# A change to a kernel

A Trainium2 kernel in raw Bass. Each change is traced through the code before it is run; then its result is given, and at the end why.

## The inputs

The reference program's inputs, by name, type and shape:

~~~text
x: float32 [4, 512, 128]
ctx_1024: float32 [4, 77, 128]
L0_attn_W_qkv: float32 [384, 128]
L0_attn_W_o: float32 [128, 128]
L0_xattn_Wq: float32 [128, 128]
L0_xattn_bq: float32 [128]
L0_xattn_Wk: float32 [128, 128]
L0_xattn_bk: float32 [128]
L0_xattn_Wv: float32 [128, 128]
L0_xattn_bv: float32 [128]
L0_xattn_Wo: float32 [128, 128]
L0_xattn_bo: float32 [128]
L0_ffn_Wg: float32 [128, 8]
L0_ffn_W1: float32 [8, 128, 512]
L0_ffn_b1: float32 [8, 512]
L0_ffn_W2: float32 [8, 512, 128]
L0_ffn_b2: float32 [8, 128]
~~~

## The kernel

This version passes the check below. Parts that the changes do not touch are left out, as marked.

~~~python
from contextlib import ExitStack
import math
import numpy as np
import concourse.bass as bass
from concourse import mybir
ALU = mybir.AluOpType
ACT = mybir.ActivationFunctionType
X_AXIS = mybir.AxisListType.X
F32 = mybir.dt.float32
BF16 = mybir.dt.bfloat16
U32 = mybir.dt.uint32
P = 128
B, S, D = 4, 512, 128
H, HD = 16, 8
C = 77
NT = S // P
G = 4
NG = H // G
E, HID, CAP = 8, 512, 256
NC = HID // P
SCALE = HD ** -0.5
EPS = 1e-5
MASKED = -1e30
DROPPED = 8192.0
ROW = D + 2
Q_PARTS = (0, 0, 0, 1, 1, 2)
K_PARTS = (0, 1, 2, 0, 1, 0)
NR = HD * len(Q_PARTS)
ALIBI_ROW = NR
MAX_ROW = 96
SCORE_ROWS = 96
UNITS = {"s": 10, "x": 4}
PAIRS = {"s": 5, "x": 2}
VALUES = {"s": 4, "x": 1}
def _s(g, b):
    return ("s", g, b)
def _x(g, b):
    return ("x", g, b)
def _residual(kind, b, *steps):
    return dict(zip(((kind + "_ot", b), (kind + "_oproj", b), ("root", kind, b), ("norm", kind, b)), steps))
CLEARS = 6
OPENING = dict(
    steps=[(None, [_s(0, 0)]), (None, [_s(1, 0)]),
           (_s(0, 0), [_s(2, 0)]), (_s(1, 0), [_s(3, 0)]), (_s(2, 0), [_s(0, 1)]), (_s(3, 0), [_s(1, 1)]),
           (_s(0, 1), [_s(2, 1)]), (_s(1, 1), [_s(3, 1)]), (_s(2, 1), []), (_s(3, 1), [_x(0, 0), _x(1, 0)])],
    rest={
        **{("load_s", g, 1): (3 + g, 0.05) for g in range(NG)}, ("load_v", 1): (6, 0.1),
        **{("clear", k): (k + 2, 0.97) for k in range(CLEARS)},
        ("q_proj", 2): (3, 0.4), ("k_proj", 2): (3, 0.5), ("v_proj", 2): (3, 0.6), ("qk_split", 0, 2): (4, 0.3), ("qk_split", 1, 2): (4, 0.6), ("qk_store", 2): (5, 0.1),
        ("q_proj", 3): (6, 0.4), ("k_proj", 3): (6, 0.5), ("v_proj", 3): (6, 0.6), ("qk_split", 0, 3): (6, 0.8), ("qk_split", 1, 3): (6, 0.99), ("qk_store", 3): (7, 0.3),
        **_residual("s", 0, (7, 0.35), (7, 0.55), (7, 0.7), (7, 0.8)),
        ("s_x1t", 0): (8, 0.1), ("s_xq", 0): (8, 0.35), ("xq_split", 0): (8, 0.5), ("xq_store", 0): (8, 0.7), ("load_x", 0): (8, 0.9),
        ("bias", 0): (9, 0.9), ("max",) + _x(0, 0): (9, 1.1),
    })
LOOP = dict(
    before=[_s(2, 1), _s(3, 1)],
    steps=[(_x(0, 0), [_x(2, 0), _x(3, 0)]), (_x(1, 0), [_s(0, 2)]), (_x(2, 0), [_s(1, 2)]), (_x(3, 0), [_s(2, 2)]),
           (_s(0, 2), [_s(3, 2)]), (_s(1, 2), []), (_s(2, 2), [_x(0, 1)]), (_s(3, 2), [_x(1, 1)])],
    rest={
        ("max",) + _x(1, 0): (0, 0.25),
        **{("load_s", g, 2): (0, 0.1) for g in range(NG)}, ("load_v", 2): (0, 0.12),
        **_residual("s", 1, (1, 0.5), (2, 0.1), (2, 0.3), (2, 0.5)),
        ("s_x1t", 1): (2, 0.95), ("s_xq", 1): (3, 0.3), ("xq_split", 1): (3, 0.4), ("xq_store", 1): (3, 0.9), ("load_x", 1): (5, 0.3),
        **_residual("x", 0, (5, 0.5), (6, 0.1), (6, 0.3), (6, 0.45)),
        ("pay", 0): (6, 0.5), ("bias", 1): (6, 0.55), ("x_x2t", 0): (6, 0.8),
        ("x_logit", 0): (7, 0.1), ("gate_exp", 0): (7, 0.2), ("pick", 0): (7, 0.4), ("x_count", 0): (7, 0.85), ("send", 0): (7, 1.1),
    })
LOAD_AT = (0, 1, 2, 3, 6, 7, 8, 9)
CLOSING = dict(
    before=[_s(2, 1), _s(3, 1)],
    steps=[(_x(0, 0), [_x(2, 0), _x(3, 0)]), (_x(1, 0), []), (_x(2, 0), []), (_x(3, 0), []), (None, []),
           (None, [_x(0, 1), _x(1, 1)]), (_x(0, 1), [_x(2, 1)]), (_x(1, 1), [_x(3, 1)]), (_x(2, 1), []), (_x(3, 1), []),
           (None, []), (None, [])],
    rest={
        **{("load_expert", e): (LOAD_AT[e], 0.6) for e in range(E)},
        ("max",) + _x(1, 0): (0, 0.25),
        **_residual("s", 1, (1, 0.5), (2, 0.1), (2, 0.3), (2, 0.5)),
        ("s_x1t", 1): (3, 0.2), ("s_xq", 1): (3, 0.3), ("xq_split", 1): (3, 0.4), ("xq_store", 1): (4, 0.5), ("load_x", 1): (4, 0.9),
        **_residual("x", 0, (5, 0.2), (5, 0.25), (5, 0.3), (5, 0.35)),
        ("pay", 0): (5, 0.4), ("bias", 1): (5, 0.4), ("max",) + _x(0, 1): (5, 1.1),
        ("x_x2t", 0): (6, 0.8),
        ("x_logit", 0): (7, 0.4), ("gate_exp", 0): (7, 0.5), ("pick", 0): (7, 0.6), ("x_count", 0): (8, 0.5), ("send", 0): (8, 0.9),
        **_residual("x", 1, (11, 0.2), (11, 0.25), (11, 0.3), (11, 0.35)),
        ("pay", 1): (11, 0.4), ("x_x2t", 1): (11, 0.4),
        ("x_logit", 1): (11, 0.5), ("gate_exp", 1): (11, 0.6), ("pick", 1): (11, 0.7), ("x_count", 1): (11, 0.8), ("send", 1): (11, 0.9),
    })
PHASES = (OPENING, LOOP, CLOSING)
MISC = ("out", "max", "q_proj", "k_proj", "v_proj", "s_ot", "s_oproj", "s_x1t", "s_xq",
        "x_ot", "x_oproj", "x_x2t", "x_logit", "x_count")
def _events(phase):
    steps, rest, before = phase["steps"], phase["rest"], phase.get("before", [None, None])
    exps = before + [exp for exp, _ in steps]
    events = []
    for j, (exp, maxes) in enumerate(steps):
        items = [(place, 3, what) for what, (step, place) in rest.items() if step == j]
        last, older = exps[j + 1], exps[j]
        if exp:
            n = PAIRS[exp[0]]
            items += [(u / n if j or phase is OPENING else 0.9 + u / n / 100, 0, ("pair", exp, u)) for u in range(n)]
        units = [("unit", group, u) for group in maxes for u in range(UNITS[group[0]])]
        items += [((k + 1) / len(units), 1, unit) for k, unit in enumerate(units)]
        items += [(1.01, 1, ("split",) + group) for group in maxes]
        if last:
            pieces = VALUES[last[0]]
            items += [((p + 0.6) / pieces, 2, ("values", last, p)) for p in range(pieces)]
            items.append((1.02, 2, ("take",) + last))
        if older:
            items.append((0.12, 2, ("out",) + older))
        if j:
            items += [(0.25, 2, ("max",) + group) for group in steps[j - 1][1] if ("max",) + group not in rest]
        events += [what for _, _, what in sorted(items, key=lambda i: i[:2])]
    return events
EVENTS = [_events(phase) for phase in PHASES]
class Plan:
    def __init__(self):
        self.at, self.total = [], []
        for events in EVENTS:
            at, n = {}, {"unit": 0, "pair": 0, "misc": 0, "values": 0, "turn": 0}
            for what in events:
                buffer = "misc" if what[0] in MISC else what[0]
                if buffer in n and not (buffer == "values" and what[2]):
                    at[what] = n[buffer]
                    n[buffer] += 1
                if what[0] == "out":
                    at["turn", what] = n["turn"]
                    n["turn"] += 1
            self.at.append(at)
            self.total.append(n)
    def before(self, phase, it, what, more=0):
        buffer = "misc" if what[0] in MISC else what[0]
        n = [t[buffer] for t in self.total]
        here = self.at[phase][what] + more
        return (here, it * n[1] + (n[0] + here) if phase == 1 else None, n[0] + (B - 2) * n[1] + here)[phase]
    def turn(self, phase, it, what):
        return self.before(phase, it, ("turn", what))
    def half(self, phase, what):
        assert all(t[what[0]] % 2 == 0 for t in self.total)
        return self.at[phase][what] % 2
    def batch(self, phase, it, b):
        return (b, it + b if phase == 1 else None, B - 2 + b)[phase]
def decoder(nc, a, out):
    plan = Plan()
    with ExitStack() as ctx:
        def sb(name, shape, dt=F32):
            return ctx.enter_context(nc.sbuf_tensor(name, shape, dt))
        def sem(name):
            return ctx.enter_context(nc.semaphore(name))
        def dram(name, shape, dt=F32):
            return nc.dram_tensor(name, shape, dt, kind="Internal").ap()
        q_d = dram("q_stack_d", (B, H, NR, S), BF16)
        k_d = dram("k_stack_d", (B, H, NR, S), BF16)
        v_d = dram("v_d", (B, P, NT * D))
        xq_d = dram("xq_stack_d", (H, NR, S), BF16)
        xk_d = dram("xk_stack_d", (H, NR, B * C), BF16)
        vx_d = dram("vx_d", (B, C, H * 32))
        x2_d = dram("x2_d", (B * S, D))
        slots_d = dram("slots_d", (E * CAP, ROW))
# ... lines 158 to 177 left out
        v_tok = sb("v_tok", [P, NT, D])
        negmax = sb("negmax", [P, NG, G, NT])
        nm_parts = sb("nm_parts", [P, NG, 3, G * NT], BF16)
        nm_rows = sb("nm_rows", [3 * G * NT, NG, P], BF16)
        u_sb = sb("u_sb", [P, 2, S])
        rsum = sb("rsum", [P, 2, NT, G])
# ... lines 184 to 211 left out
        x2_t = sb("x2_t", [P, S])
        pay = sb("pay", [P, 2, NT, ROW])
        logit = sb("logit", [P, NT, E])
        prob = sb("prob", [P, NT, E])
        stat4 = sb("stat4", [P, 8, NT])
        pick = sb("pick", [P, NT, E])
        hot = sb("hot", [P, 2, NT, E])
        hotb = sb("hotb", [P, 2, NT, E], BF16)
# ... lines 220 to 242 left out
        p_unit = [ctx.enter_context(nc.psum_tensor(f"p_unit{i}", [P, S], F32)) for i in range(2)]
        p_pair = [ctx.enter_context(nc.psum_tensor(f"p_pair{i}", [P, 2 * S], F32)) for i in range(2)]
        p_out = ctx.enter_context(nc.psum_tensor("p_out", [P, S], F32))
        p_misc = ctx.enter_context(nc.psum_tensor("p_misc", [P, S], F32))
# ... lines 247 to 253 left out
        high_done = sem("high_done")
        qk_split = sem("qk_split")
        parts_out = [sem(f"parts_out{b}") for b in range(B)]
        ctx_filled, ctx_read = sem("ctx_filled"), sem("ctx_read")
        ctx_split = sem("ctx_split")
        ctx_out = sem("ctx_out")
        stack_in = {k: [sem(f"stack_in_{k}{g}") for g in range(NG)] for k in "sx"}
        xkv_in = sem("xkv_in")
        tok_in = sem("tok_in")
# ... lines 263 to 270 left out
        nm_step = {k: sem(f"nm_step_{k}") for k in "sx"}
        max_in = {k: [sem(f"max_in_{k}{g}") for g in range(NG)] for k in "sx"}
        norm_step = {k: sem(f"norm_step_{k}") for k in "sx"}
        ln_step = {k: sem(f"ln_step_{k}") for k in "sx"}
        ln_pow = {k: sem(f"ln_pow_{k}") for k in "sx"}
        ln_done = {k: sem(f"ln_done_{k}") for k in "sx"}
        bias_added = sem("bias_added")
        xq_split = sem("xq_split")
        xq_out = sem("xq_out")
        route_step = sem("route_step")
# ... lines 281 to 283 left out
        sent = sem("sent")
        slots_in = [sem(f"slots_in{k}") for k in range(NG)]
        we_in = [sem(f"we_in{e}") for e in range(E)]
        xs_filled, xs_read = sem("xs_filled"), sem("xs_read")
# ... lines 288 to 302 left out
        SPLITS = 4
        LN_STEPS = 3
        HOT_STEP = 16
        PICK_STEP = 19
        ROUTE_STEPS = 31
        MASKS = PAIRS["s"]
        ALL_FILLED = 3
        CONSTS = ((wx[:], a["wx_t"]), (ctx_t[:], a["ctx_t"]), (b_col[:], a["b_col"]),
# ... lines 311 to 314 left out
        def pair_parts(kind, u):
            if kind == "x":
                return [(2 * u + i, 0, i * S) for i in range(2)]
            if u < 2:
                return [(2 * u + i, 0, i * S) for i in range(2)]
            if u < 4:
                return [(2 * (u - 2) + i, t, i * S + at) for i in range(2) for t, at in ((3, 0), (1, P))]
            return [(i, 2, i * 2 * P) for i in range(4)]
        def prob_place(i, t):
            for u in range(PAIRS["s"]):
                for head, tile, at in pair_parts("s", u):
                    if (head, tile) == (i, t):
                        return u, at
        def hold(engine, sem, value):
            engine.wait_ge(sem, value)
            if not isinstance(value, int):
                engine.sem_inc(held, 1)
        def load_stacks(sp, g, b):
            for stack, src in ((stack_q["s"], q_d), (stack_k["s"], k_d)):
                sp.dma_start(stack[0:NR, G * g:G * g + G, :],
                             src[b, G * g:G * g + G].rearrange("h r s -> r h s")).then_inc(stack_in["s"][g], 16)
        def store_parts(sp, b, parts, order):
            for which in order:
                for n in range(6):
                    sp.dma_start((q_d, k_d)[which][b, :, HD * n:HD * (n + 1), :],
                                 parts[:, (Q_PARTS, K_PARTS)[which][n], which, :]).then_inc(parts_out[b], 16)
        def split(engine, E, src, parts, sem, base):
            E.tensor_copy(parts[0], src).then_inc(sem, 1)
            hold(engine, sem, base + 1)
            E.tensor_tensor(src, src, parts[0], ALU.subtract).then_inc(sem, 1)
            hold(engine, sem, base + 2)
            E.tensor_copy(parts[1], src).then_inc(sem, 1)
            hold(engine, sem, base + 3)
            E.tensor_tensor(parts[2], src, parts[1], ALU.subtract).then_inc(sem, 1)
        def phases(engine, body):
            body(0, None)
            with engine.Fori(0, B - 2) as i:
                body(1, i)
            body(2, None)
        @block.sync
        def _(sp):
# ... lines 356 to 368 left out
            hold(sp, parts_out[0], 16 * 12)
            for g in range(NG):
                load_stacks(sp, g, 0)
            hold(sp, qk_split, 6)
            store_parts(sp, 1, qk_parts, range(2))
            hold(sp, v_read, 2)
# ... lines 375 to 381 left out
            def body(phase, it):
                at = lambda what, more=0: plan.before(phase, it, what, more)
                for what in EVENTS[phase]:
                    name, b = what[0], plan.batch(phase, it, what[-1] if isinstance(what[-1], int) else 0)
                    if name == "max":
                        kind, g = what[1:3]
                        hold(sp, misc_read, at(what, 1))
                        sp.dma_start(stack_q[kind][MAX_ROW:MAX_ROW + 3, G * g:G * g + G, :].rearrange("c h (t q) -> c (h t) q", q=P),
                                     nm_rows[:, g, :]).then_inc(max_in[kind][g], 16)
                    if name == "load_s":
                        g = what[1]
                        if phase == 0:
                            if g == 0:
                                hold(sp, parts_out[1], 16 * 13)
                            hold(sp, pair_read, at(("pair", _s(g, 0), PAIRS["s"] - 1), 1))
                        elif g == 0:
                            hold(sp, pair_read, at(("pair", _x(0, 0), 0)))
                            for done in parts_out[2:]:
                                hold(sp, done, 16 * 13)
                        load_stacks(sp, g, b)
                    if name == "load_v":
                        hold(sp, v_put, NG * b)
                        sp.dma_start(v_tok[:].rearrange("p t d -> p (t d)"), v_d[b]).then_inc(vtok_in, 16)
                    if name == "qk_store":
                        hold(sp, qk_split, 6 * b)
                        store_parts(sp, b, qk_parts, range(2))
                        hold(sp, misc_read, at(("v_proj", what[1]), 1))
                        sp.dma_start(v_d[b], v_stage[:]).then_inc(parts_out[b], 16)
                    if name == "s_oproj" and phase < 2:
                        hold(sp, misc_read, at(what, 1))
                        sp.dma_start(x_tok[:], a["x"][bass.ds((b + 1) * S, S), :].rearrange("(t p) d -> p t d", p=P)).then_inc(tok_in, 16)
                    if name == "xq_store":
                        hold(sp, xq_split, 3 * (b + 1))
                        for n in range(6):
                            sp.dma_start(xq_d[:, HD * n:HD * (n + 1), :], xq_parts[:, Q_PARTS[n], :]).then_inc(xq_out, 16)
                    if name == "load_x":
                        if phase == 0:
                            hold(sp, ctx_out, 16 * 7)
                            hold(sp, x_ready, 3)
                            sp.dma_start(stack_k["x"][MAX_ROW:MAX_ROW + 3, :, 0:C], a["c_ones"][:, :, 0:C]).then_inc(rows_in, 16)
                        else:
                            hold(sp, pv_done["x"], NG * b)
                        sp.dma_start(stack_k["x"][0:NR, :, 0:C],
                                     xk_d[:, :, bass.ds(b * C, C)].rearrange("h r c -> r h c")).then_inc(xkv_in, 16)
                        sp.dma_start(v_x[0:C].rearrange("c h n -> c (h n)"), vx_d[b]).then_inc(xkv_in, 16)
                        hold(sp, xq_out, 16 * 6 * (b + 1))
                        for g in range(NG):
                            sp.dma_start(stack_q["x"][0:NR, G * g:G * g + G, :],
                                         xq_d[G * g:G * g + G].rearrange("h r s -> r h s")).then_inc(stack_in["x"][g], 16)
                    if name == "load_expert":
                        e = what[1]
                        if e == 0:
                            hold(sp, pair_read, at(("pair", _x(0, 0), 0)))
                            sp.dma_start(b1[:], a["b1"]).then_inc(we_in[0], 16)
                            sp.dma_start(b2[:], a["b2"].partition_broadcast(P)).then_inc(we_in[0], 16)
                        sp.dma_start(w1[:, e, :], a["w1"][e]).then_inc(we_in[e], 16)
                        sp.dma_start(w2[:, e, :], a["w2"][e]).then_inc(we_in[e], 16)
                    if name == "pay":
                        hold(sp, ln_done["x"], b + 1)
                        sp.dma_start(x2_d[bass.ds(b * S, S), :].rearrange("(t p) d -> p t d", p=P),
                                     pay[:, 0, :, 0:D]).then_inc(x2_out, 16)
            phases(sp, body)
            hold(sp, sent, 16 * CLEARS + 16 * 2 * NT * B)
            for k in range(NG):
                sp.dma_start(xs[:, 2 * k:2 * k + 2].rearrange("p e t c -> p (e t) c"),
                             slots_d[2 * k * CAP:2 * (k + 1) * CAP, :].rearrange("(t p) c -> p t c", p=P)).then_inc(slots_in[k], 16)
            rows = lambda t, k, b: t[(k * B + b) * S:(k * B + b + 1) * S, :].rearrange("(t p) d -> p t d", p=P)
            hold(sp, x2_out, 16 * B)
            hold(sp, pv_done["x"], NG * B)
            for b in range(B):
                sp.dma_start(fin[0][:, b], rows(x2_d, 0, b)).then_inc(x2_in, 16)
# ... lines 453 to 461 left out
        def _(pe):
            def mm(dst, lhs, rhs, start=True, stop=True):
                return nc.tensor.matmul(dst, lhs, rhs, start=start, stop=stop)
            pe.wait_ge(w_in, 16)
            for b in range(2):
# ... lines 467 to 472 left out
                last.then_inc(proj_filled, 1)
            pe.wait_ge(consts_in, 16 * len(CONSTS))
            mm(p_misc[:, 0:B * C], wx[:, 1, :], ctx_t[:]).then_inc(ctx_filled, 1)
            for b in range(B):
# ... lines 477 to 483 left out
            pe.wait_ge(rows_in, 48)
            def unit(phase, it, what):
                _, (kind, g, rel), u = what
                n = plan.before(phase, it, what)
                if u == 0:
                    need = plan.batch(phase, it, rel) + 1
                    pe.wait_ge(stack_in[kind][g], (32 if kind == "s" else 16) * need)
                    if kind == "x":
                        pe.wait_ge(xkv_in, 32 * need)
                        if phase == 0:
                            pe.wait_ge(rows_in, 64)
                if not (phase == 0 and n < 2):
                    pe.wait_ge(unit_read, n - 1)
                bank = p_unit[plan.half(phase, what)]
                sq, sk = stack_q[kind], stack_k[kind]
                if kind == "x":
                    for i in range(G):
                        last = mm(bank[:, i * C:(i + 1) * C], sq[0:SCORE_ROWS, G * g + i, u * P:(u + 1) * P],
                                  sk[0:SCORE_ROWS, G * g + i, 0:C])
                else:
                    if u < 4:
                        parts = [(u, 3, 0)]
                    elif u < 8:
                        parts = [(u - 4, 2, 0), (u - 4, 0, 3 * P)]
                    else:
                        parts = [(2 * (u - 8), 1, 0), (2 * (u - 8) + 1, 1, 2 * P)]
                    for i, t, at in parts:
                        keys = (t + 1) * P
                        mm(bank[:, at:at + keys], sq[0:SCORE_ROWS, G * g + i, t * P:(t + 1) * P],
                           sk[0:SCORE_ROWS, G * g + i, 0:keys], stop=False)
                        last = mm(bank[:, at + t * P:at + keys], identb[:], causal[:], start=False)
                last.then_inc(unit_filled, 1)
            def pair(phase, it, what):
                _, (kind, g, rel), u = what
                n = plan.before(phase, it, what)
                if u == 0:
                    pe.wait_ge(max_in[kind][g], 16 * (plan.batch(phase, it, rel) + 1))
                if not (phase == 0 and n < 2):
                    pe.wait_ge(pair_read, n - 1)
                bank = p_pair[plan.half(phase, what)]
                sq, sk = stack_q[kind], stack_k[kind]
                for i, t, at in pair_parts(kind, u):
                    h = G * g + i
                    last = mm(bank[:, at:at + (S - t * P)], sk[:, h, t * P:(t + 1) * P], sq[:, h, t * P:S])
                last.then_inc(pair_filled, 1)
            def values(phase, it, what):
                _, (kind, g, rel), piece = what
                done = NG * plan.batch(phase, it, rel) + g
                if piece == 0:
                    if kind == "s":
                        pe.wait_ge(v_put, done + 1)
                    n = plan.before(phase, it, what)
                    if not (phase == 0 and n == 0):
                        pe.wait_ge(out_read, n)
                pr = probs[kind][:, g % 2]
                if kind == "x":
                    pe.wait_ge(pair_read, plan.before(phase, it, ("pair", what[1], PAIRS["x"] - 1), 1))
                    for i in range(G):
                        last = mm(p_out[32 * i:32 * i + 32, :], v_x[:, G * g + i, :],
                                  pr[:, i // 2, (i % 2) * S:(i % 2 + 1) * S])
                    last.then_inc(pv_done[kind], 1)
                    return
                t, pairs = ((0, 2), (1, 4), (3, 4), (2, 5))[piece]
                pe.wait_ge(masked, PAIRS["s"] * done + pairs)
                for i in range(G):
                    u, at = prob_place(i, t)
                    last = mm(p_out[32 * i:32 * i + 32, t * P:S], v_s[:, t, G * g + i, :],
                              pr[:, u, at:at + S - t * P], start=(piece == 0), stop=(piece == 3))
                if piece == 3:
                    last.then_inc(pv_done[kind], 1)
            def body(phase, it):
                for what in EVENTS[phase]:
                    name = what[0]
                    if name in ("unit", "pair", "values"):
                        {"unit": unit, "pair": pair, "values": values}[name](phase, it, what)
                    if name not in MISC:
                        continue
                    b = plan.batch(phase, it, what[-1])
                    n = plan.before(phase, it, what)
                    if not (phase == 0 and n == 0):
                        pe.wait_ge(misc_read, n)
                    if name == "out":
                        kind, g = what[1:3]
                        pe.wait_ge(out_read, plan.turn(phase, it, what) + 1)
                        for t in range(NT):
                            last = nc.tensor.transpose(p_misc[:, t * P:(t + 1) * P], u_sb[:, g % 2, t * P:(t + 1) * P], ident[:])
                    if name == "max":
                        kind, g = what[1:3]
                        hold(pe, nm_step[kind], SPLITS * (NG * b + g + 1))
                        last = nc.tensor.transpose(p_misc[0:3 * G * NT, 0:P // 2].bitcast(BF16),
                                                   nm_parts[:, g, :, :].rearrange("p c n -> p (c n)"), identb[:])
                    if name in ("q_proj", "k_proj"):
                        if name == "q_proj":
                            pe.wait_ge(xt_in[b], 16)
                        last = mm(p_misc[:], w_qkv[:, int(name == "k_proj"), :], x_t[:, b * S:(b + 1) * S])
                    if name == "v_proj":
                        for t in range(NT):
# ... lines 581 to 609 left out
            def tokens(e):
                if e % 2 == 0:
                    pe.wait_ge(slots_in[e // 2], 16)
                if e >= 2:
                    pe.wait_ge(xs_read, e - 1)
                for t in range(2):
                    last = nc.tensor.transpose(p_unit[e % 2][:, t * P:(t + 1) * P], xs[:, e, t, 0:D], ident[:])
                last.then_inc(xs_filled, 1)
            def hidden(e):
                pe.wait_ge(xs_read, e + 1)
                pe.wait_ge(we_in[e], 64 if e == 0 else 32)
                if e >= 2:
                    pe.wait_ge(h_done, NC * (e - 1))
                for c in range(NC):
                    mm(p_pair[e % 2][:, c * CAP:(c + 1) * CAP], w1[:, e, c * P:(c + 1) * P], xs_t[:, e, :]).then_inc(h_filled, 1)
            def result(e):
                bank = (p_out, p_misc)[e % 2]
                pe.wait_ge(h_done, NC * (e + 1))
                if e >= 2:
                    pe.wait_ge(y_step, 2 * (e - 2) + 1)
                for t in range(2):
                    for c in range(NC):
                        last = mm(bank[:, t * D:(t + 1) * D], h_t[:, e % 2, c, t * P:(t + 1) * P], w2[:, e, c * D:(c + 1) * D],
                                  start=(c == 0), stop=(c == NC - 1))
                last.then_inc(y_filled, 1)
            pe.wait_ge(misc_read, plan.before(2, None, ("x_count", 1), 1))
            tokens(0)
            tokens(1)
# ... lines 638 to 645 left out
        def _(act):
            for b in range(2):
                act.wait_ge(proj_filled, 3 * b + 1)
                nc.scalar.mul((qk_first if b == 0 else qk)[:, 0, :], p_pair[b][:, 0:S], SCALE).then_inc(q_read, 1)
                act.wait_ge(proj_filled, 3 * b + 2)
                nc.scalar.copy((qk_first if b == 0 else qk)[:, 1, :], p_pair[b][:, S:2 * S]).then_inc(k_read, 1)
                if b:
                    act.wait_ge(q_read, 2)
                    act.wait_ge(k_read, 2)
                    nc.scalar.copy(qk_parts[:, 0], qk[:]).then_inc(high_done, 1)
                act.wait_ge(proj_filled, 3 * b + 3)
                nc.scalar.copy(v_tok[:].rearrange("p t d -> p (t d)") if b == 0 else v_stage[:], p_unit[b][:]).then_inc(v_read, 1)
            act.wait_ge(consts_in, 16 * len(CONSTS))
            nc.scalar.mul(bq_s[:], b_col[:, 0:1], SCALE).then_inc(bq_ready, 1)
            act.wait_ge(ctx_filled, 1)
            act.wait_ge(bq_ready, 1)
            nc.scalar.activation(xk, p_misc[:, 0:B * C], ACT.Identity, bias=b_col[:, 1:2]).then_inc(ctx_read, 1)
            act.wait_ge(parts_out[0], 16 * 12)
            def body(phase, it):
                for what in EVENTS[phase]:
# ... lines 666 to 675 left out
                    if name == "take":
                        kind, g = what[1:3]
                        act.wait_ge(pv_done[kind], NG * b + g + 1)
                        nc.scalar.copy(u_sb[:, g % 2, :], p_out[:]).then_inc(out_read, 1)
                    if name == "max":
                        act.wait_ge(misc_filled, plan.before(phase, it, what, 1))
                        nc.scalar.copy(nm_rows[:, what[2], :], p_misc[0:3 * G * NT, 0:P // 2].bitcast(BF16)).then_inc(misc_read, 1)
                    if name in ("q_proj", "k_proj"):
                        which = int(name == "k_proj")
                        act.wait_ge(misc_filled, plan.before(phase, it, what, 1))
                        if which == 0:
                            act.wait_ge(qk_split, 6 * (b - 1))
                            act.wait_ge(parts_out[b - 1], 16 * 13)
                            nc.scalar.mul(qk[:, 0, :], p_misc[:], SCALE).then_inc(q_read, 1)
# ... lines 690 to 700 left out
                    if name == "s_xq":
                        act.wait_ge(misc_filled, plan.before(phase, it, what, 1))
                        if phase:
                            act.wait_ge(xq_split, 3 * b)
                            act.wait_ge(xq_out, 16 * 6 * b)
                        nc.scalar.activation(xq[:], p_misc[:], ACT.Identity, bias=bq_s[:], scale=SCALE).then_inc(xq_read, 1)
                        act.wait_ge(xq_read, b + 1)
                        nc.scalar.copy(xq_parts[:, 0], xq[:]).then_inc(misc_read, 1)
                    if name == "gate_exp":
                        act.wait_ge(misc_read, plan.before(phase, it, ("x_logit",) + what[1:], 1))
                        nc.scalar.activation(prob[:], logit[:], ACT.Exp).then_inc(route_exp, 1)
            phases(act, body)
            for e in range(E):
# ... lines 714 to 718 left out
                for c in range(NC):
                    act.wait_ge(h_filled, NC * e + 2 * (c // 2) + 2)
                    nc.scalar.activation(h_t[:, i, c, :], p_pair[i][:, c * CAP:(c + 1) * CAP], ACT.Gelu_apprx_tanh,
                                         bias=b1[:, e, c:c + 1]).then_inc(h_done, 1)
        @block.vector
        def _(dve):
            nc.vector.memset(ones[:], 1.0).then_inc(filled, 1)
            nc.vector.memset(stack_k["s"][:].bitcast(F32), 0.0).then_inc(filled, 1)
            def split_rest(b, which):
                src, parts, base = qk[:, which], qk_parts[:, :, which], 6 * (b - 1) + 3 * which
                nc.vector.tensor_tensor(src, src, parts[:, 0], ALU.subtract).then_inc(qk_split, 1)
                dve.wait_ge(qk_split, base + 1)
                nc.vector.tensor_copy(parts[:, 1], src).then_inc(qk_split, 1)
                dve.wait_ge(qk_split, base + 2)
                nc.vector.tensor_tensor(parts[:, 2], src, parts[:, 1], ALU.subtract).then_inc(qk_split, 1)
            for which in range(2):
                dve.wait_ge((q_read, k_read)[which], 1)
# ... lines 736 to 743 left out
            dve.wait_ge(vx_ready, 1)
            dve.wait_ge(consts_in, 16 * len(CONSTS))
            for b in range(B):
                nc.vector.tensor_tensor(vx_all[:, b, :, 0:HD], p_out[0:C, b * D:(b + 1) * D].rearrange("c (h d) -> c h d", d=HD),
                                        bv_row[0:C].rearrange("c (h d) -> c h d", d=HD), ALU.add).then_inc(ctx_read, 1)
            nc.vector.memset(stack_k["x"][:].bitcast(F32), 0.0).then_inc(x_ready, 1)
            def spread(kind, b):
                step, base = ln_step[kind], LN_STEPS * b
                for t in range(NT):
                    last = nc.vector.bn_stats(stats[kind][:, t, :], r[kind][:, t, :])
                last.then_inc(step, 1)
                hold(dve, step, base + 1)
                for t in range(NT):
                    last = nc.vector.bn_aggr(mv[kind][:, t, :], stats[kind][:, t, :])
                last.then_inc(step, 1)
                dve.wait_ge(step, base + 2)
                nc.vector.tensor_scalar(var_eps[kind][:], mv[kind][:, :, 1], EPS, None, ALU.add).then_inc(step, 1)
            def norm(kind, b, put):
                dve.wait_ge(ln_pow[kind], b + 1)
                for t in range(NT):
                    last = nc.vector.tensor_scalar(put(t), r[kind][:, t, :], mv[kind][:, t, 0:1], rstd[kind][:, t:t + 1],
                                                   ALU.subtract, ALU.mult)
                last.then_inc(ln_done[kind], 1)
            def weigh(e):
                i = e % 2
                dve.wait_ge(y_filled, e + 1)
                nc.vector.tensor_tensor(yb[:, i], (p_out, p_misc)[i][:, 0:2 * D].rearrange("p (t d) -> p t d", t=2),
                                        b2[:, e, :].unsqueeze(1).broadcast_to([P, 2, D]), ALU.add).then_inc(y_step, 1)
                dve.wait_ge(y_step, 2 * e + 1)
                for t in range(2):
                    last = nc.vector.tensor_scalar(ys[:, e, t, :], yb[:, i, t, :], xs[:, e, t, D:D + 1], None, ALU.mult)
                last.then_inc(y_step, 1)
            def route(phase, it, rel, part):
                k = [{"x_logit": 0, "pick": 1, "x_count": PICK_STEP}[part]]
                bx = plan.batch(phase, it, rel)
                def step(ins):
                    k[0] += 1
                    ins.then_inc(route_step, 1)
                    dve.wait_ge(route_step, ROUTE_STEPS * bx + k[0])
                def per_token(t):
                    return t.unsqueeze(2).broadcast_to([P, NT, E])
                V = nc.vector
                if part == "x_logit":
                    dve.wait_ge(misc_filled, plan.before(phase, it, ("x_logit", rel), 1))
                    lg = p_misc[:, 0:NT * E].rearrange("p (t e) -> p t e", e=E)
                    step(V.tensor_reduce(stat4[:, 0, :], lg, X_AXIS, ALU.max, negate=True))
# ... lines 790 to 812 left out
                if part == "x_count":
                    dve.wait_ge(misc_filled, plan.before(phase, it, ("x_count", rel), 1))
                    cum = p_misc[:, 0:2 * NT * E].rearrange("p (k t e) -> p k t e", k=2, t=NT)
                    tot = p_misc[:, 2 * NT * E:4 * NT * E].rearrange("p (k t e) -> p k t e", k=2, t=NT)
# ... lines 817 to 819 left out
                    step(V.tensor_scalar(first_used[:], tile_base[:, 0, NT, :], float(CAP), None, ALU.min))
                    dve.wait_ge(misc_read, plan.before(phase, it, ("x_count", rel), 1))
                    V.tensor_scalar(used[:, 0], pos[:, 0], float(CAP), DROPPED, ALU.is_ge, ALU.mult)
                    step(V.tensor_tensor(used[:, 1], pos[:, 1], first_used[:].unsqueeze(1).broadcast_to([P, NT, E]), ALU.add))
# ... lines 824 to 834 left out
            def body(phase, it):
                for what in EVENTS[phase]:
# ... lines 837 to 856 left out
                    if name == "out":
# ... lines 858 to 860 left out
                        nc.vector.reciprocal(rsum[:, g % 2], u[:, :, :, HD]).then_inc(norm_step[kind], 1)
                        dve.wait_ge(norm_step[kind], NG * b + g + 1)
                        nc.vector.tensor_tensor(o_tok[kind][:, :, G * HD * g:G * HD * (g + 1)].rearrange("p t (i d) -> p t i d", i=G),
                                                u[:, :, :, 0:HD], rsum[:, g % 2].unsqueeze(3).broadcast_to([P, NT, G, HD]),
# ... lines 865 to 877 left out
                    if name == "qk_split":
                        dve.wait_ge(misc_read, plan.before(phase, it, (("q_proj", "k_proj")[what[1]], what[2]), 1))
                        split_rest(b, what[1])
                    if name == "xq_split":
                        dve.wait_ge(misc_read, plan.before(phase, it, ("s_xq", what[1]), 1))
                        base = 3 * b
                        nc.vector.tensor_tensor(xq[:], xq[:], xq_parts[:, 0], ALU.subtract).then_inc(xq_split, 1)
                        dve.wait_ge(xq_split, base + 1)
                        nc.vector.tensor_copy(xq_parts[:, 1], xq[:]).then_inc(xq_split, 1)
                        dve.wait_ge(xq_split, base + 2)
                        nc.vector.tensor_tensor(xq_parts[:, 2], xq[:], xq_parts[:, 1], ALU.subtract).then_inc(xq_split, 1)
                    if name == "norm":
                        if what[1] == "s":
# ... lines 891 to 893 left out
                        else:
                            dve.wait_ge(sent, 16 * CLEARS + 16 * 2 * NT * b)
                            norm("x", b, lambda t: pay[:, 0, t, 0:D])
                    if name in ("x_logit", "pick", "x_count"):
# ... lines 898 to 909 left out
            def last_norm(b):
                dve.wait_ge(fin_pow, b + 1)
                for t in range(NT):
                    last = nc.vector.tensor_scalar(fin[3][:, b, t, :], fin[0][:, b, t, :], fin_mv[:, b, t, 0:1], fin_rstd[:, b, t:t + 1],
                                                   ALU.subtract, ALU.mult)
                last.then_inc(fin_ready, 1)
            for b in range(B):
# ... lines 917 to 926 left out
                dve.wait_ge(fin_step, 4 * b + 3)
                nc.vector.tensor_scalar(fin_rstd[:, b], fin_mv[:, b, :, 1], EPS, None, ALU.add).then_inc(fin_step, 1)
                if b:
                    last_norm(b - 1)
            last_norm(B - 1)
        @block.gpsimd
        def _(pool):
# ... lines 934 to 945 left out
            def body(phase, it):
                for what in EVENTS[phase]:
# ... lines 948 to 999 left out
                    if name == "pay":
                        hold(pool, ln_done["x"], b + 1)
                        g_.tensor_copy(pay[:, 1, :, 0:D], pay[:, 0, :, 0:D]).then_inc(pay_copied, 1)
                    if name == "send":
                        hold(pool, pay_copied, b + 1)
# ... lines 1005 to 1019 left out
            def last_root(b):
                hold(pool, fin_step, 4 * (b + 1))
                g_.tensor_tensor(fin_rstd[:, b], fin_rstd[:, b], minus_half[:], ALU.pow).then_inc(fin_pow, 1)
# ... lines 1023 to 1029 left out
    def bf16_bits(v):
        return (np.ascontiguousarray(v, np.float32).view(np.uint32) >> 16).astype(np.uint16)
# ... lines 1032 to 1037 left out
    rest = alibi
    for _ in range(3):
        parts.append(bf16_bits(rest))
        rest = rest - (parts[-1].astype(np.uint32) << 16).view(np.float32)
# ... lines 1042 to 1054 left out
def kernel(**inputs):
# ... lines 1056 to 1074 left out
    aps = {k: nc.dram_tensor(f"in_{k}", v.shape, mybir.dt.from_np(v.dtype), kind="ExternalInput").ap() for k, v in arrays.items()}
    aps.update({k: ap.bitcast(BF16) for k, ap in aps.items() if arrays[k].dtype == np.uint16})
    out = nc.dram_tensor("out", (B * S, D), F32, kind="ExternalOutput").ap()
# ... lines 1078 to 1081 left out
~~~

## The check

Each version is built for the chip and then run in the instruction-level simulator with its race detector on. The run must end, and the outputs must be finite and agree with the reference within bounds. A version can fail by a data race, a semaphore race, a deadlock, NaN or inf, wrong values, a read of memory that it has not written, or a refusal by the build. The simulator fills memory that was never written with NaN and refuses most reads of bytes that still belong to an earlier tile.

## Change 1, to the kernel above

~~~diff
--- before.py
+++ after.py
@@ -32,84 +32,186 @@
 UNITS = {"s": 10, "x": 4}
 PAIRS = {"s": 5, "x": 2}
 VALUES = {"s": 4, "x": 1}
+CLEARS = 6
 def _s(g, b):
     return ("s", g, b)
 def _x(g, b):
     return ("x", g, b)
-def _residual(kind, b, *steps):
-    return dict(zip(((kind + "_ot", b), (kind + "_oproj", b), ("root", kind, b), ("norm", kind, b)), steps))
-CLEARS = 6
 OPENING = dict(
-    steps=[(None, [_s(0, 0)]), (None, [_s(1, 0)]),
-           (_s(0, 0), [_s(2, 0)]), (_s(1, 0), [_s(3, 0)]), (_s(2, 0), [_s(0, 1)]), (_s(3, 0), [_s(1, 1)]),
-           (_s(0, 1), [_s(2, 1)]), (_s(1, 1), [_s(3, 1)]), (_s(2, 1), []), (_s(3, 1), [_x(0, 0), _x(1, 0)])],
-    rest={
-        **{("load_s", g, 1): (3 + g, 0.05) for g in range(NG)}, ("load_v", 1): (6, 0.1),
-        **{("clear", k): (k + 2, 0.97) for k in range(CLEARS)},
-        ("q_proj", 2): (3, 0.4), ("k_proj", 2): (3, 0.5), ("v_proj", 2): (3, 0.6), ("qk_split", 0, 2): (4, 0.3), ("qk_split", 1, 2): (4, 0.6), ("qk_store", 2): (5, 0.1),
-        ("q_proj", 3): (6, 0.4), ("k_proj", 3): (6, 0.5), ("v_proj", 3): (6, 0.6), ("qk_split", 0, 3): (6, 0.8), ("qk_split", 1, 3): (6, 0.99), ("qk_store", 3): (7, 0.3),
-        **_residual("s", 0, (7, 0.35), (7, 0.55), (7, 0.7), (7, 0.8)),
-        ("s_x1t", 0): (8, 0.1), ("s_xq", 0): (8, 0.35), ("xq_split", 0): (8, 0.5), ("xq_store", 0): (8, 0.7), ("load_x", 0): (8, 0.9),
-        ("bias", 0): (9, 0.9), ("max",) + _x(0, 0): (9, 1.1),
+    exps=[None, None, _s(0, 0), _s(1, 0), _s(2, 0), _s(3, 0), _s(0, 1), _s(1, 1), _s(2, 1), _s(3, 1)],
+    units={
+        _s(0, 0): (0.00, 1.00),
+        _s(1, 0): (1.00, 2.00),
+        _s(2, 0): (2.00, 3.00),
+        _s(3, 0): (3.00, 4.00),
+        _s(0, 1): (4.00, 5.00),
+        _s(1, 1): (5.00, 6.00),
+        _s(2, 1): (6.00, 7.00),
+        _s(3, 1): (7.00, 8.00),
+        _x(0, 0): (9.00, 9.50),
+        _x(1, 0): (9.50, 10.00),
+    },
+    at={
+        ("clear", 0): 2.97,
+        ("load_s", 0, 1): 3.05,
+        ("q_proj", 2): 3.40,
+        ("k_proj", 2): 3.50,
+        ("v_proj", 2): 3.60,
+        ("clear", 1): 3.97,
+        ("load_s", 1, 1): 4.05,
+        ("qk_split", 0, 2): 4.30,
+        ("qk_split", 1, 2): 4.60,
+        ("clear", 2): 4.97,
+        ("load_s", 2, 1): 5.05,
+        ("qk_store", 2): 5.10,
+        ("clear", 3): 5.97,
+        ("load_s", 3, 1): 6.05,
+        ("load_v", 1): 6.10,
+        ("q_proj", 3): 6.40,
+        ("k_proj", 3): 6.50,
+        ("v_proj", 3): 6.60,
+        ("qk_split", 0, 3): 6.80,
+        ("clear", 4): 6.97,
+        ("qk_split", 1, 3): 6.99,
+        ("qk_store", 3): 7.30,
+        ("s_ot", 0): 7.35,
+        ("s_oproj", 0): 7.55,
+        ("root", "s", 0): 7.70,
+        ("norm", "s", 0): 7.80,
+        ("clear", 5): 7.97,
+        ("s_x1t", 0): 8.10,
+        ("s_xq", 0): 8.35,
+        ("xq_split", 0): 8.50,
+        ("xq_store", 0): 8.70,
+        ("load_x", 0): 8.90,
+        ("bias", 0): 9.90,
+        ("max",) + _x(0, 0): 10.10,
     })
 LOOP = dict(
     before=[_s(2, 1), _s(3, 1)],
-    steps=[(_x(0, 0), [_x(2, 0), _x(3, 0)]), (_x(1, 0), [_s(0, 2)]), (_x(2, 0), [_s(1, 2)]), (_x(3, 0), [_s(2, 2)]),
-           (_s(0, 2), [_s(3, 2)]), (_s(1, 2), []), (_s(2, 2), [_x(0, 1)]), (_s(3, 2), [_x(1, 1)])],
-    rest={
-        ("max",) + _x(1, 0): (0, 0.25),
-        **{("load_s", g, 2): (0, 0.1) for g in range(NG)}, ("load_v", 2): (0, 0.12),
-        **_residual("s", 1, (1, 0.5), (2, 0.1), (2, 0.3), (2, 0.5)),
-        ("s_x1t", 1): (2, 0.95), ("s_xq", 1): (3, 0.3), ("xq_split", 1): (3, 0.4), ("xq_store", 1): (3, 0.9), ("load_x", 1): (5, 0.3),
-        **_residual("x", 0, (5, 0.5), (6, 0.1), (6, 0.3), (6, 0.45)),
-        ("pay", 0): (6, 0.5), ("bias", 1): (6, 0.55), ("x_x2t", 0): (6, 0.8),
-        ("x_logit", 0): (7, 0.1), ("gate_exp", 0): (7, 0.2), ("pick", 0): (7, 0.4), ("x_count", 0): (7, 0.85), ("send", 0): (7, 1.1),
+    exps=[_x(0, 0), _x(1, 0), _x(2, 0), _x(3, 0), _s(0, 2), _s(1, 2), _s(2, 2), _s(3, 2)],
+    units={
+        _x(2, 0): (0.00, 0.50),
+        _x(3, 0): (0.50, 1.00),
+        _s(0, 2): (1.00, 2.00),
+        _s(1, 2): (2.00, 3.00),
+        _s(2, 2): (3.00, 4.00),
+        _s(3, 2): (4.00, 5.00),
+        _x(0, 1): (6.00, 7.00),
+        _x(1, 1): (7.00, 8.00),
+    },
+    at={
+        ("load_s", 0, 2): 0.10,
+        ("load_s", 1, 2): 0.10,
+        ("load_s", 2, 2): 0.10,
+        ("load_s", 3, 2): 0.10,
+        ("load_v", 2): 0.12,
+        ("max",) + _x(1, 0): 0.25,
+        ("s_ot", 1): 1.50,
+        ("s_oproj", 1): 2.10,
+        ("root", "s", 1): 2.30,
+        ("norm", "s", 1): 2.50,
+        ("s_x1t", 1): 2.95,
+        ("s_xq", 1): 3.30,
+        ("xq_split", 1): 3.40,
+        ("xq_store", 1): 3.90,
+        ("load_x", 1): 5.30,
+        ("x_ot", 0): 5.50,
+        ("x_oproj", 0): 6.10,
+        ("root", "x", 0): 6.30,
+        ("norm", "x", 0): 6.45,
+        ("pay", 0): 6.50,
+        ("bias", 1): 6.55,
+        ("x_x2t", 0): 6.80,
+        ("x_logit", 0): 7.10,
+        ("gate_exp", 0): 7.20,
+        ("pick", 0): 7.40,
+        ("x_count", 0): 7.85,
+        ("send", 0): 8.10,
     })
-LOAD_AT = (0, 1, 2, 3, 6, 7, 8, 9)
 CLOSING = dict(
     before=[_s(2, 1), _s(3, 1)],
-    steps=[(_x(0, 0), [_x(2, 0), _x(3, 0)]), (_x(1, 0), []), (_x(2, 0), []), (_x(3, 0), []), (None, []),
-           (None, [_x(0, 1), _x(1, 1)]), (_x(0, 1), [_x(2, 1)]), (_x(1, 1), [_x(3, 1)]), (_x(2, 1), []), (_x(3, 1), []),
-           (None, []), (None, [])],
-    rest={
-        **{("load_expert", e): (LOAD_AT[e], 0.6) for e in range(E)},
-        ("max",) + _x(1, 0): (0, 0.25),
-        **_residual("s", 1, (1, 0.5), (2, 0.1), (2, 0.3), (2, 0.5)),
-        ("s_x1t", 1): (3, 0.2), ("s_xq", 1): (3, 0.3), ("xq_split", 1): (3, 0.4), ("xq_store", 1): (4, 0.5), ("load_x", 1): (4, 0.9),
-        **_residual("x", 0, (5, 0.2), (5, 0.25), (5, 0.3), (5, 0.35)),
-        ("pay", 0): (5, 0.4), ("bias", 1): (5, 0.4), ("max",) + _x(0, 1): (5, 1.1),
-        ("x_x2t", 0): (6, 0.8),
-        ("x_logit", 0): (7, 0.4), ("gate_exp", 0): (7, 0.5), ("pick", 0): (7, 0.6), ("x_count", 0): (8, 0.5), ("send", 0): (8, 0.9),
-        **_residual("x", 1, (11, 0.2), (11, 0.25), (11, 0.3), (11, 0.35)),
-        ("pay", 1): (11, 0.4), ("x_x2t", 1): (11, 0.4),
-        ("x_logit", 1): (11, 0.5), ("gate_exp", 1): (11, 0.6), ("pick", 1): (11, 0.7), ("x_count", 1): (11, 0.8), ("send", 1): (11, 0.9),
+    exps=[_x(0, 0), _x(1, 0), _x(2, 0), _x(3, 0), None, None, _x(0, 1), _x(1, 1), _x(2, 1), _x(3, 1), None, None],
+    units={
+        _x(2, 0): (0.00, 0.50),
+        _x(3, 0): (0.50, 1.00),
+        _x(0, 1): (5.00, 5.50),
+        _x(1, 1): (5.50, 6.00),
+        _x(2, 1): (6.00, 7.00),
+        _x(3, 1): (7.00, 8.00),
+    },
+    at={
+        ("max",) + _x(1, 0): 0.25,
+        ("load_expert", 0): 0.60,
+        ("s_ot", 1): 1.50,
+        ("load_expert", 1): 1.60,
+        ("s_oproj", 1): 2.10,
+        ("root", "s", 1): 2.30,
+        ("norm", "s", 1): 2.50,
+        ("load_expert", 2): 2.60,
+        ("s_x1t", 1): 3.20,
+        ("s_xq", 1): 3.30,
+        ("xq_split", 1): 3.40,
+        ("load_expert", 3): 3.60,
+        ("xq_store", 1): 4.50,
+        ("load_x", 1): 4.90,
+        ("x_ot", 0): 5.20,
+        ("x_oproj", 0): 5.25,
+        ("root", "x", 0): 5.30,
+        ("norm", "x", 0): 5.35,
+        ("pay", 0): 5.40,
+        ("bias", 1): 5.40,
+        ("max",) + _x(0, 1): 6.10,
+        ("load_expert", 4): 6.60,
+        ("x_x2t", 0): 6.80,
+        ("x_logit", 0): 7.40,
+        ("gate_exp", 0): 7.50,
+        ("load_expert", 5): 7.60,
+        ("pick", 0): 7.60,
+        ("x_count", 0): 8.50,
+        ("load_expert", 6): 8.60,
+        ("send", 0): 8.90,
+        ("load_expert", 7): 9.60,
+        ("x_ot", 1): 11.20,
+        ("x_oproj", 1): 11.25,
+        ("root", "x", 1): 11.30,
+        ("norm", "x", 1): 11.35,
+        ("pay", 1): 11.40,
+        ("x_x2t", 1): 11.40,
+        ("x_logit", 1): 11.50,
+        ("gate_exp", 1): 11.60,
+        ("pick", 1): 11.70,
+        ("x_count", 1): 11.80,
+        ("send", 1): 11.90,
     })
 PHASES = (OPENING, LOOP, CLOSING)
 MISC = ("out", "max", "q_proj", "k_proj", "v_proj", "s_ot", "s_oproj", "s_x1t", "s_xq",
         "x_ot", "x_oproj", "x_x2t", "x_logit", "x_count")
 def _events(phase):
-    steps, rest, before = phase["steps"], phase["rest"], phase.get("before", [None, None])
-    exps = before + [exp for exp, _ in steps]
-    events = []
-    for j, (exp, maxes) in enumerate(steps):
-        items = [(place, 3, what) for what, (step, place) in rest.items() if step == j]
-        last, older = exps[j + 1], exps[j]
-        if exp:
-            n = PAIRS[exp[0]]
-            items += [(u / n if j or phase is OPENING else 0.9 + u / n / 100, 0, ("pair", exp, u)) for u in range(n)]
-        units = [("unit", group, u) for group in maxes for u in range(UNITS[group[0]])]
-        items += [((k + 1) / len(units), 1, unit) for k, unit in enumerate(units)]
-        items += [(1.01, 1, ("split",) + group) for group in maxes]
-        if last:
-            pieces = VALUES[last[0]]
-            items += [((p + 0.6) / pieces, 2, ("values", last, p)) for p in range(pieces)]
-            items.append((1.02, 2, ("take",) + last))
-        if older:
-            items.append((0.12, 2, ("out",) + older))
-        if j:
-            items += [(0.25, 2, ("max",) + group) for group in steps[j - 1][1] if ("max",) + group not in rest]
-        events += [what for _, _, what in sorted(items, key=lambda i: i[:2])]
-    return events
+    at = dict(phase["at"])
+    items = []
+    exps = phase.get("before", [None, None]) + phase["exps"]
+    for j, group in enumerate(exps, start=-2):
+        if not group:
+            continue
+        if j >= 0:
+            n = PAIRS[group[0]]
+            items += [(j + u / n, ("pair", group, u)) for u in range(n)]
+        if -1 <= j < len(phase["exps"]) - 1:
+            pieces = VALUES[group[0]]
+            start = at.pop(("values",) + group, j + 1 + 0.6 / pieces)
+            items += [(start + p / pieces, ("values", group, p)) for p in range(pieces)]
+            at.setdefault(("take",) + group, j + 2.02)
+        if -2 <= j < len(phase["exps"]) - 2:
+            at.setdefault(("out",) + group, j + 2.12)
+    for group, (first, last) in phase["units"].items():
+        n = UNITS[group[0]]
+        items += [(first + (last - first) * (k + 1) / n, ("unit", group, k)) for k in range(n)]
+        at.setdefault(("split",) + group, last + 0.01)
+        if last + 0.25 < len(phase["exps"]):
+            at.setdefault(("max",) + group, last + 0.25)
+    items += [(place, what) for what, place in at.items()]
+    return [what for _, what in sorted(items, key=lambda i: i[0])]
 EVENTS = [_events(phase) for phase in PHASES]
 class Plan:
     def __init__(self):
~~~

### Trace

1. The diff, hunk by hunk.
- `_residual` goes; `CLEARS` moves. No buffer is touched.
- `OPENING`, `LOOP`, `CLOSING`: `steps` and `rest` become `exps`, `units` and `at`, with absolute positions (step + place). The issue order on every engine comes from these, so `p_unit`, `p_pair`, `p_out`, `p_misc` and the semaphores counted by `Plan` follow.
- Paired x units get half-step ranges, for example `_x(2, 0): (0.00, 0.50)`.
- `_events`: per-step sorting by (place, priority) becomes one sort of the whole phase by position alone, with ties left in insertion order. The `0.9 + u / n / 100` place for the first pairs of `LOOP` and `CLOSING` goes.

2. What does the sort change? Before, everything of step j was emitted before step j+1, even at places 1.01, 1.02 or 1.1. Now an item at place 1.0 or more of step j competes with the start of step j+1. Pairs sit at `j + u / n`, so u = 0 is at exactly j. The last unit of step j-1 is at exactly j too, and pairs are inserted first, so pair 0 now precedes that unit, the splits (+0.01) and the takes (+0.02). Since every printed body walks `EVENTS[phase]` in list order, an event that waits on a later one of the list is the danger. Old items beyond place 1 have to be checked one by one.

3. Are all events still produced, with the same counts? Pairs, for `j >= 0`: the same groups. Values, `-1 <= j < len - 1`: in `LOOP`, j = -1 (`_s(3, 1)`) to 6 (`_s(2, 2)`), as with the old `last`. Out, `-2 <= j < len - 2`: j = -2 to 5, as with `older`. Default maxes: `last + 0.25 < len` drops `_x(1, 1)` in `LOOP` (8.25 is not below 8) and `_x(1, 0)` in `OPENING` (10.25), both of which are `at` entries of the next phase. Totals match, so the parity assert of `half` is undisturbed.

4. Does pair 0 ahead of the last unit hurt? Take `OPENING` at 3.0: pair `_s(1, 0)` 0, then unit `_s(2, 0)` 9. The pair waits `max_in["s"][1]`, fed by the max at 2.25. The unit waits on `unit_read` only, for earlier units. Pair and unit use different PSUM tensors. Nothing in that waits on a later event.

5. Does a take after pair 0 hurt? Take of group j is at j+2.02, pair 0 of group j+2 at j+2.0. They share the `probs` half g % 2, but the values of group j end at j+1+0.9 (s) or j+1.6 (x), still ahead on PE. The next values, at j+2.15 or later, wait on `out_read` after the take; out at j+2.12 does too. The ACT lines of the pair are left out of body. The order that they need from the list is present.

6. Earlier maxes for x: does moving max `_x(2, 0)` from 1.25 to 0.75 overwrite `nm_rows` too soon? ACT copies `nm_rows[:, what[2], :]` with no wait on the earlier DMA out of it. That DMA is covered through `max_in`, PE's pair, and ACT's read of the pair. For g = 2 the previous max is s(2, 1) at opening 7.25, whose pairs run from 8.0. In a middle loop trip the previous is s(2, 2) at 4.25, with pairs from 6.0. Both come before 0.75 of the following trip. g = 0, max `_x(0, 1)` at 7.25: s(0, 2) has pairs from 4.0. This is covered. Split `_x(2, 0)` is at 0.51, ahead of its max.

7. `LOOP` pairs of `_x(0, 0)`, now at 0.0 and 0.5 rather than 0.9: PE at u = 0 executes `pe.wait_ge(max_in[kind][g], 16 * (plan.batch(phase, it, rel) + 1))`. For it = 0 that is 16, fed by max `_x(0, 0)` at 10.10, the end of `OPENING`. For it = 1 it is 32, fed by max `_x(0, 1)` at 7.25 of trip 0. `load_s` at 0.10 holds on `pair_read` as counted before this pair, that is, on pairs of s(3, 1) and earlier. No cycle forms.

8. The remaining items past place 1: opening max `_x(0, 0)` (9, 1.1) and loop send (7, 1.1) end their phases, so no step follows inside the list. The third is closing max `_x(0, 1)`, formerly (5, 1.1), now `("max",) + _x(0, 1): 6.10`. Does step 6 have a pair that needs it? `CLOSING` `exps` index 6 is `_x(0, 1)`, so `("pair", _x(0, 1), 0)` is at 6.0 and u = 1 at 6.5. The units are at (5.00, 5.50); the default would be 5.75, but `setdefault` keeps the explicit 6.10. The list therefore holds pair 0 before the max that feeds it.

9. The values: batch(2, None, 1) = B - 2 + 1 = 3, so the pair waits `max_in["x"][0]` >= 16 * 4 = 64. Increments of that semaphore, from SP's `.then_inc(max_in[kind][g], 16)`: opening b = 0 gives 16, loop trips 0 and 1 (max at 7.25, b = 1 and 2) give 48. The fourth comes from closing's max at 6.10. SP there holds on `misc_read` past that event, which ACT raises after `misc_filled`, which needs PE's transpose into `p_misc`. PE's transpose is behind PE's own pair at 6.0 in program order. PE waits for a DMA that depends on a later PE instruction.

10. Could anything else bring 64? `max_in["x"][0]` is incremented only in the `max` branch of SP, once per max x event with g = 0. `CLOSING` has just one. The cycle is on every schedule. In the old order (5, 1.1) was emitted within step 5, before step 6's pairs, so the cycle is new.

11. Other places in `CLOSING`: max `_x(1, 1)` at 6.25 precedes its pair at 7.0; `_x(2, 1)` at 7.25 precedes 8.0; `_x(3, 1)` at 8.25 precedes 9.0. `x_ot` 0 at 5.20 follows out `_x(3, 0)` at 5.12; `x_ot` 1 at 11.20 follows out at 11.12. These are sound.

12. Weighing. The Trainium skill's hang page names an unsatisfiable set of semaphore waits as one of the usual causes of a kernel-level hang, and step 9 is one. No earlier data race follows from the printed lines, though some ACT, DVE and GpSimd branches are left out. The forecast is that the kernel runs through the opening and both loop trips, then stops in the closing phase with PE waiting for 64 on `max_in["x"][0]` at 48.

Verdict before the run: it deadlocks (chance of passing: 3 in 100).

### Result

The version deadlocked.

~~~text
DeadlockException: Deadlock detected!
simulate(): machine quiescent with 41 timeline(s) still parked — deadlock:
  core 0 I-2463: parked on SemWait { wait: SyncWait { sync_type: semaphore, id: 150, ant_name: Some("max_in_x0"), wait_mode: sem_ge_imm, wait_value: Some(64), wait_reg: None }, receive_overhead_ns: 12 }
  core 0 I-3240: parked on SemWait { wait: SyncWait { sync_type: semaphore, id: 136, ant_name: Some("pair_filled"), wait_mode: sem_ge_imm, wait_value: Some(105), wait_reg: None }, receive_overhead_ns: 8 }
  core 0 I-386: parked on SemWait { wait: SyncWait { sync_type: semaphore, id: 143, ant_name: Some("misc_read"), wait_mode: sem_ge_imm, wait_value: Some(91), wait_reg: None }, receive_overhead_ns: 0 }
[cut]
~~~

## Trying a fix

Steps 8 and 9 found it. `max_in_x0` stands at 48 against 64. `pair_filled` 105 is the first closing pair of `_x(0, 1)`, after 40 + 56 + 8 pairs; `misc_read` 91 is its max, after 75 + 15 misc events. The message is cut after three waits.

~~~diff
--- before.py
+++ after.py
@@ -162,5 +162,5 @@
         ("pay", 0): 5.40,
         ("bias", 1): 5.40,
-        ("max",) + _x(0, 1): 6.10,
+        ("max",) + _x(0, 1): 5.75,
         ("load_expert", 4): 6.60,
         ("x_x2t", 0): 6.80,
~~~

At 5.75 the max follows its last unit (5.50) and split (5.51) and precedes its pair at 6.0, so the transpose is issued before the wait for 64. It stays the sixteenth misc event of `CLOSING`, after `x_oproj` at 5.25, and no total changes. The previous reader of that maximum row is the pair of `_x(0, 0)`, long past. The remaining risk is a second fault in the closing steps that no run has reached, and some branches there are left out. Chance of passing: 93 in 100.

The patched version passed the check.

The run confirms that the closing phase now ends with outputs in bounds; the patched version was not run on a chip. The patch cures the fault and keeps the single sort. It gives up only the old place behind all units and the split of `_x(1, 1)`: at 5.75 the max precedes the last two units and that split. 5.75 is also what `last + 0.25` would give without the entry. The printed lines show no other place to mend.

## Why change 1 failed

The rule, from the code: each printed body walks `EVENTS[phase]` in list order, so no wait may need, directly or through other engines, what its own engine issues only for a later event of the list. The step-by-step emission protected these lines: all of step 5, place 1.1 included, came before step 6.

A chip would hang too (not run): the hang page lists an unsatisfiable set of semaphore waits as a usual cause.

The trace in hindsight. Steps 8 to 10 decided it, and they hold. The failing run settles that the opening and both loop trips do not stop the run first, as step 12 forecast, since the parked waits belong to the closing phase. The patched version settles, for the simulator, the doubt of step 5, which rested on left-out ACT lines for the pair, and that of step 6 about the earlier maxes and `nm_rows`.

To carry over. When a schedule sorted step by step becomes one sort over absolute positions, list every item whose old place was 1.0 or more and check that it still precedes the event of the next step that waits on it.
